# A change to a kernel

A Trainium2 kernel in Tile. Each change is traced through the code before it is run; then its result is given, and at the end why.

## The reference

~~~python
import numpy as np
import jax
import jax.numpy as jnp
def _softmax(x, axis=-1):
    return jax.nn.softmax(x, axis=axis)
def _gelu(x):
    return jax.nn.gelu(x, approximate=True)
def _silu(x):
    return jax.nn.silu(x)
def _sigmoid(x):
    return jax.nn.sigmoid(x)
def _layernorm(x, axis=-1, eps=1e-05):
    m = jnp.mean(x, axis=axis, keepdims=True)
    v = jnp.var(x, axis=axis, keepdims=True)
    return (x - m) / jnp.sqrt(v + eps)
def _scatter_add(tgt, idx, src, axis=0):
    return tgt.at[idx].add(src)
def _segment_sum(src, seg, n):
    return jax.ops.segment_sum(src, seg, n)
kernel_name = 'mk_seq_postln_d1_jaxref_r4_8a79c0'
def setup_inputs(seed: int=0):
    np.random.seed(seed)
    _w = jnp.asarray
    def _L0_attn_setup():
        import jax, jax.numpy as jnp
        import numpy as np
        from functools import partial
        B_, L_, H_, DIN_, K_, N_, R_ = (2, 512, 256, 512, 4, 16, 64)
        def _selective_scan(x, delta, A, Bm, Cm, D):
            dA = jnp.exp(jnp.einsum('bld,dn->bldn', delta, A))
            dBx = jnp.einsum('bld,bln->bldn', delta * x, Bm)
            b, l, d, n = dA.shape
            def step(z, inp):
                dA_t, dBx_t, c_t = inp
                z = dA_t * z + dBx_t
                y = jnp.einsum('bdn,bn->bd', z, c_t)
                return (z, y)
            z0 = jnp.zeros((b, d, n), x.dtype)
            _, ys = jax.lax.scan(step, z0, (jnp.moveaxis(dA, 1, 0), jnp.moveaxis(dBx, 1, 0), jnp.moveaxis(Cm, 1, 0)))
            y = jnp.moveaxis(ys, 0, 1)
            return y + x * D
        key = jax.random.key(seed)
        ks = jax.random.split(key, 9)
        s = lambda f: 1.0 / f ** 0.5
        A = jnp.tile(jnp.arange(1, N_ + 1, dtype=jnp.float32)[None, :], (DIN_, 1))
        return {'hidden_states': jax.random.normal(ks[0], (B_, L_, H_), jnp.float32), 'w_in': jax.random.normal(ks[1], (2 * DIN_, H_), jnp.float32) * s(H_), 'w_conv': jax.random.normal(ks[2], (DIN_, 1, K_), jnp.float32) * s(DIN_), 'w_xproj': jax.random.normal(ks[3], (R_ + 2 * N_, DIN_), jnp.float32) * s(DIN_), 'w_dt': jax.random.normal(ks[4], (DIN_, R_), jnp.float32) * s(R_), 'b_dt': jnp.zeros((DIN_,), jnp.float32), 'A_log': jnp.log(A), 'D': jnp.ones((DIN_,), jnp.float32), 'w_out': jax.random.normal(ks[5], (H_, DIN_), jnp.float32) * s(DIN_)}
    _L0_attn_in = _L0_attn_setup()
    def _L0_ffn_setup():
        import jax, jax.numpy as jnp
        import numpy as np
        NUM_HEADS = 16
        TOP_K = 2
        key = jax.random.key(seed)
        ks = jax.random.split(key, 5)
        B, S, D, E = (4, 512, 256, 8)
        scale = 0.02
        return {'x': jax.random.normal(ks[0], (B, S, D), dtype=jnp.float32), 'W_qkv': jax.random.normal(ks[1], (D, 3 * D), dtype=jnp.float32) * scale, 'b_qkv': jnp.zeros((3 * D,), dtype=jnp.float32), 'W_gate': jax.random.normal(ks[2], (D, E), dtype=jnp.float32) * scale, 'b_gate': jnp.zeros((E,), dtype=jnp.float32), 'W_experts': jax.random.normal(ks[3], (E, D, D), dtype=jnp.float32) * scale, 'b_experts': jnp.zeros((E, D), dtype=jnp.float32)}
    _L0_ffn_in = _L0_ffn_setup()
    _d = {'L0_attn_hidden_states': _L0_attn_in['hidden_states'], 'L0_attn_w_in': _L0_attn_in['w_in'], 'L0_attn_w_conv': _L0_attn_in['w_conv'], 'L0_attn_w_xproj': _L0_attn_in['w_xproj'], 'L0_attn_w_dt': _L0_attn_in['w_dt'], 'L0_attn_b_dt': _L0_attn_in['b_dt'], 'L0_attn_A_log': _L0_attn_in['A_log'], 'L0_attn_D': _L0_attn_in['D'], 'L0_attn_w_out': _L0_attn_in['w_out'], 'L0_ffn_W_qkv': _L0_ffn_in['W_qkv'], 'L0_ffn_b_qkv': _L0_ffn_in['b_qkv'], 'L0_ffn_W_gate': _L0_ffn_in['W_gate'], 'L0_ffn_b_gate': _L0_ffn_in['b_gate'], 'L0_ffn_W_experts': _L0_ffn_in['W_experts'], 'L0_ffn_b_experts': _L0_ffn_in['b_experts']}
    _x0 = _d['L0_attn_hidden_states']
    _d['L0_attn_hidden_states'] = jax.random.normal(jax.random.fold_in(jax.random.key(seed), 1), (8, 1024, 256), dtype=_x0.dtype)
    del _x0
    return _d
def reference(L0_attn_hidden_states, L0_attn_w_in, L0_attn_w_conv, L0_attn_w_xproj, L0_attn_w_dt, L0_attn_b_dt, L0_attn_A_log, L0_attn_D, L0_attn_w_out, L0_ffn_W_qkv, L0_ffn_b_qkv, L0_ffn_W_gate, L0_ffn_b_gate, L0_ffn_W_experts, L0_ffn_b_experts):
    def _L0_attn_ref(hidden_states, w_in, w_conv, w_xproj, w_dt, b_dt, A_log, D, w_out):
        import jax, jax.numpy as jnp
        import numpy as np
        from functools import partial
        B_, L_, H_, DIN_, K_, N_, R_ = (2, 512, 256, 512, 4, 16, 64)
        def _selective_scan(x, delta, A, Bm, Cm, D):
            dA = jnp.exp(jnp.einsum('bld,dn->bldn', delta, A))
            dBx = jnp.einsum('bld,bln->bldn', delta * x, Bm)
            b, l, d, n = dA.shape
            def step(z, inp):
                dA_t, dBx_t, c_t = inp
                z = dA_t * z + dBx_t
                y = jnp.einsum('bdn,bn->bd', z, c_t)
                return (z, y)
            z0 = jnp.zeros((b, d, n), x.dtype)
            _, ys = jax.lax.scan(step, z0, (jnp.moveaxis(dA, 1, 0), jnp.moveaxis(dBx, 1, 0), jnp.moveaxis(Cm, 1, 0)))
            y = jnp.moveaxis(ys, 0, 1)
            return y + x * D
        b, l, h = hidden_states.shape
        d_in, n = A_log.shape
        hs_res = hidden_states @ w_in.T
        hs, res = (hs_res[..., :d_in], hs_res[..., d_in:])
        xc = jnp.moveaxis(hs, 1, 2)
        xc = jax.lax.conv_general_dilated(xc, w_conv, window_strides=(1,), padding=[(K_ - 1, 0)], dimension_numbers=('NCH', 'OIH', 'NCH'), feature_group_count=d_in)
        hs = jax.nn.silu(jnp.moveaxis(xc, 1, 2))
        A = -jnp.exp(A_log)
        x_dbl = hs @ w_xproj.T
        dt, Bm, Cm = (x_dbl[..., :R_], x_dbl[..., R_:R_ + n], x_dbl[..., R_ + n:])
        delta = jax.nn.softplus(dt @ w_dt.T + b_dt)
        y = _selective_scan(hs, delta, A, Bm, Cm, D)
        y = y * jax.nn.silu(res)
        return y @ w_out.T
    def _L0_ffn_ref(x, W_qkv, b_qkv, W_gate, b_gate, W_experts, b_experts):
        import jax, jax.numpy as jnp
        import numpy as np
        NUM_HEADS = 16
        TOP_K = 2
        B, S, D = x.shape
        H = NUM_HEADS
        hd = D // H
        E = W_gate.shape[-1]
        qkv = (x @ W_qkv + b_qkv).reshape(B, S, 3, H, hd)
        q, k, v = (qkv[:, :, 0], qkv[:, :, 1], qkv[:, :, 2])
        attn = jnp.einsum('bqhd,bkhd->bhqk', q, k) / jnp.sqrt(jnp.asarray(hd, x.dtype))
        attn = jax.nn.softmax(attn, axis=-1)
        attn_out = jnp.einsum('bhqk,bkhd->bqhd', attn, v).reshape(B, S, D)
        gate = jax.nn.softmax(x @ W_gate + b_gate, axis=-1)
        top_g, top_i = jax.lax.top_k(gate, TOP_K)
        combine = jnp.sum(jax.nn.one_hot(top_i, E, dtype=x.dtype) * top_g[..., None], axis=2)
        expert_out = jnp.einsum('bsd,edf->bsef', x, W_experts) + b_experts
        moe_out = jnp.einsum('bsef,bse->bsf', expert_out, combine)
        return attn_out + moe_out
    x = L0_attn_hidden_states
    x = _layernorm(x + _L0_attn_ref(x, L0_attn_w_in, L0_attn_w_conv, L0_attn_w_xproj, L0_attn_w_dt, L0_attn_b_dt, L0_attn_A_log, L0_attn_D, L0_attn_w_out), axis=-1)
    x = _layernorm(x + _L0_ffn_ref(x, L0_ffn_W_qkv, L0_ffn_b_qkv, L0_ffn_W_gate, L0_ffn_b_gate, L0_ffn_W_experts, L0_ffn_b_experts), axis=-1)
    return x
_drawn_inputs = setup_inputs
def setup_inputs(seed=0):
    import zlib
    import numpy as np
    out = dict(_drawn_inputs(seed))
    spreads = {'L0_attn_b_dt': (0.0, 2.0),
     'L0_attn_D': (1.0, 0.6),
     'L0_ffn_b_qkv': (0.0, 0.1),
     'L0_ffn_b_gate': (0.0, 0.1),
     'L0_ffn_b_experts': (0.0, 0.329)}
    factors = {'L0_attn_w_xproj': 8.0,
     'L0_attn_w_dt': 8.0,
     'L0_attn_A_log': 28.819,
     'L0_ffn_W_qkv': 5.679}
    for name, (base, spread) in spreads.items():
        noise = np.random.default_rng([zlib.crc32(name.encode()), seed]).standard_normal(out[name].shape)
        drawn = base * np.exp(spread * noise) if base else spread * noise
        out[name] = jnp.asarray(drawn.astype(out[name].dtype))
    for name, factor in factors.items():
        out[name] = (out[name] * factor).astype(out[name].dtype)
    return out
~~~

## The kernel

This version passes the check below. Parts that the changes do not touch are left out, as marked.

~~~python
from contextlib import ExitStack
import concourse.bass as bass
import concourse.tile as tile
from concourse import mybir
from concourse._compat import with_exitstack
from concourse.masks import make_identity
F32 = mybir.dt.float32
F32R = mybir.dt.float32r
AF = mybir.ActivationFunctionType
ALU = mybir.AluOpType
AX = mybir.AxisListType
PSUM = bass.MemoryType.PSUM
DRAM = bass.MemoryType.DRAM
P = 128
H = 256
DIN = 512
NS = 16
R = 64
KC = 4
CH = DIN // P
HK = H // P
LT = 512
NH = 16
HD = 16
NE = 8
EPS = 1e-5
def step(gen):
    if gen is not None:
        next(gen, None)
def drain(gen):
    if gen is not None:
        for _ in gen:
            pass
SLOTS = """
ph1 e12 ph2 e13 ph3 e14 e15 po0
po1 po2 po3 - - pc0 pc1 -
- - - yt0 yt1 pr0 pr1 pg
- q0 q1 v0 v1 pc2 pc3 q2
- px0 px1 q3 e0 pd0 pd1 gt
- e1 bi0 e2 bi1 pd2 pd3 e3
- e4 e5 e6 - pr2 pr3 e7
- e8 e9 pt0 pt1 e10 e11 ph0
""".split()
@with_exitstack
def scan_moe_layer(
    ctx, tc, ident, x, w_in, w_conv, w_x, w_dt, b_dt, a_log, d_skip, w_out, sel, rep,
    w_gate, b_gate, w_exp, b_exp, w_qkv, b_qk, acc, qk, v,
):
    nc = tc.nc
    NB, L, _ = x.shape
    NSTEP = L // LT
    TT = LT // P
    NM, NR, ND = 4, 4, 32
    ORDER = (0, 2, 1, 3)
    wp = ctx.enter_context(tc.tile_pool(name="s_w", bufs=1))
    p1 = ctx.enter_context(tc.tile_pool(name="s_1", bufs=1))
    p2 = ctx.enter_context(tc.tile_pool(name="s_2", bufs=2))
    p4 = ctx.enter_context(tc.tile_pool(name="s_4", bufs=4))
    p5 = ctx.enter_context(tc.tile_pool(name="s_5", bufs=5))
    p6 = ctx.enter_context(tc.tile_pool(name="s_6", bufs=6))
    ps_y = ctx.enter_context(tc.tile_pool(name="s_psy", bufs=1, space=PSUM))
    ps_a = ctx.enter_context(tc.tile_pool(name="s_psa", bufs=3, space=PSUM))
    ps_b = ctx.enter_context(tc.tile_pool(name="s_psb", bufs=1, space=PSUM))
    ps_m = ctx.enter_context(tc.tile_pool(name="s_psm", bufs=3, space=PSUM))
    dp = ctx.enter_context(tc.tile_pool(name="s_dram", bufs=2, space=DRAM))
    steps = [(b, s) for b in range(NB) for s in range(NSTEP)]
    NSTEPS, QUADS = len(steps), CH * 4
    K = NSTEPS * QUADS
    work = [{} for _ in steps]
    quads = {}
    def load_x(i, tag):
        b, s = steps[i]
        pool = p1 if tag == "xp" else p2
        t = work[i][tag] = pool.tile([P, TT, H], F32, tag=tag, name=f"{tag}_{b}_{s}")
        nc.sync.dma_start(t, x[b, s * LT : (s + 1) * LT, :].rearrange("(t p) h -> p t h", p=P))
    load_x(0, "xp")
    wi = wp.tile([P, HK, 2 * DIN], F32, name="wi")
    nc.sync.dma_start(wi, w_in.rearrange("(k p) d -> p k d", p=P))
    wc = wp.tile([P, CH, NR], F32, name="wc")
    nc.sync.dma_start(wc, w_conv)
    sl = wp.tile([P, ND], F32, name="sl")
    nc.sync.dma_start(sl, sel)
    wx = wp.tile([P, CH, R + 48], F32, name="wx")
    nc.vector.memset(wx, 0.0)
    wxr = w_x.rearrange("(c p) r -> p c r", p=P)
    nc.sync.dma_start(wx[:, :, 0 : R + NS], wxr[:, :, 0 : R + NS])
    nc.sync.dma_start(wx[:, :, R + 32 : R + 48], wxr[:, :, R + NS : R + 2 * NS])
    wd = wp.tile([R, DIN], F32, name="wd")
    nc.sync.dma_start(wd, w_dt)
    bd = wp.tile([P, CH], F32, name="bd")
    nc.sync.dma_start(bd, b_dt)
    dd = wp.tile([P, CH], F32, name="dd")
    nc.sync.dma_start(dd, d_skip)
    am = wp.tile([P, CH, 4, NR], F32, name="am")
    nc.sync.dma_start(am.rearrange("p c g r -> p (c g r)"), a_log)
    wo = wp.tile([P, CH, H], F32, name="wo")
    nc.sync.dma_start(wo, w_out.rearrange("(c p) h -> p c h", p=P))
    rp = wp.tile([R + NS, 2, P], F32, name="rp")
    nc.sync.dma_start(rp[R : R + NS].rearrange("n g p -> n (g p)"), rep)
    cw = wp.tile([P, CH, NR, ND], F32, name="cw")
    for c in range(CH):
        for r in range(NR):
            nc.vector.tensor_scalar_mul(cw[:, c, r, :], sl, wc[:, c, r : r + 1])
    amf = am.rearrange("p c g r -> p (c g r)")
    nc.scalar.activation(amf, amf, AF.Exp)
    nc.vector.tensor_scalar_mul(amf, amf, -1.0)
    dg = wp.tile([P, CH, P], F32, name="dg")
    for c in range(CH):
        nc.vector.tensor_scalar_mul(dg[:, c, :], ident, dd[:, c : c + 1])
    half = wp.tile([P, TT], F32, name="half")
    nc.gpsimd.memset(half, -0.5)
    zero = wp.tile([P, KC - 1], F32, name="zero")
    nc.gpsimd.memset(zero, 0.0)
    wg = wp.tile([P, HK, NE], F32, name="wg")
    nc.sync.dma_start(wg, w_gate.rearrange("(k p) e -> p k e", p=P))
    bg = wp.tile([1, NE], F32, name="bg")
    nc.sync.dma_start(bg, b_gate.unsqueeze(0))
    one = wp.tile([1, P], F32, name="one")
    nc.gpsimd.memset(one, 1.0)
    be = rp[0:NE].rearrange("n g p -> n (g p)")
    nc.sync.dma_start(be, b_exp)
    wr = wp.tile([P, HK, 3 * H], F32, name="wr")
    nc.sync.dma_start(wr, w_qkv.rearrange("(k p) f -> p k f", p=P))
    bqk = wp.tile([P, 2, HK], F32, name="bqk")
    nc.sync.dma_start(bqk, b_qk)
    lower = wp.tile([P, NE, NE], F32, name="lower")
    nc.gpsimd.memset(lower, 1.0)
    nc.gpsimd.affine_select(
        out=lower, in_=lower, compare_op=ALU.is_gt, fill=0.0, base=0,
        pattern=[[1, NE], [-1, NE]], channel_multiplier=0,
    )
    state = wp.tile([P, CH, 4, NR], F32, name="state")
    def bank(name):
        return ps_m.tile([P, LT], F32, tag="mm", name=name)
    def transposed(name, xt, k):
        pt = bank(name)
        for t in range(TT):
            nc.tensor.transpose(pt[:, t * P : (t + 1) * P], xt[:, t, k * P : (k + 1) * P], ident)
        return pt
    def unit_pt(i, k):
        o = work[i]
        pt = transposed(f"pt_{i}_{k}", o["xp"], k)
        if k == 0:
            o["xT"] = p1.tile([P, HK, LT], F32, tag="xT", name=f"xT_{i}")
        yield 2, lambda: nc.scalar.copy(o["xT"][:, k, :], pt)
    def project(name, i, col):
        pr = bank(name)
        for k in range(HK):
            nc.tensor.matmul(pr, wi[:, k, col : col + P], work[i]["xT"][:, k, :], start=(k == 0), stop=(k == HK - 1))
        return pr
    def load_taps(i, c):
        b, s = steps[i]
        t = work[i]["hx", c] = p2.tile([P, NR, LT], F32, tag="hx", name=f"hx_{i}_{c}")
        src = work[i]["hd", c].rearrange("(r d) t -> d r t", d=ND)
        for k in range(KC):
            nc.sync.dma_start(t[ND * k : ND * k + ND], src[:, :, s * LT + k : s * LT + k + LT])
    def unit_ph(i, c):
        b, s = steps[i]
        o = work[i]
        ph = project(f"ph_{i}_{c}", i, c * P)
        hd = work[i - 1]["hd", c] if s else dp.tile([P, KC - 1 + L], F32, tag=f"hd{c}", name=f"hd_{b}_{c}")
        o["hd", c] = hd
        def read():
            hs = p4.tile([P, LT], F32, tag="st", name=f"hs_{i}_{c}")
            nc.scalar.copy(hs, ph)
            if s == 0:
                nc.sync.dma_start(hd[:, 0 : KC - 1], zero)
            nc.sync.dma_start(hd[:, KC - 1 + s * LT : KC - 1 + (s + 1) * LT], hs)
            if c < 2:
                load_taps(i, c)
        yield 2, read
    def unit_pc(i, c):
        o = work[i]
        pc = o["pc", c] = bank(f"pc_{i}_{c}")
# ... lines 175 to 179 left out
        def read():
            for d in (c - 1, c):
                o["u", d] = p6.tile([P, LT], F32, tag="u", name=f"u_{i}_{d}")
                nc.scalar.activation(o["u", d], o.pop(("pc", d)), AF.Silu)
        if c % 2:
            yield 2, read
    def unit_px(i, j):
# ... lines 187 to 189 left out
        px = o["px"]
        for c in (2 * j, 2 * j + 1):
            nc.tensor.matmul(px[: R + 48, :], wx[:, c, :], o["u", c], start=(c == 0), stop=(c == CH - 1))
        def read():
            xd = o["xd"] = p2.tile([R + 48, LT], F32, tag="xd", name=f"xd_{i}")
            nc.scalar.copy(xd, px[: R + 48, :])
            bc = o["bc"] = dp.tile([2, NS, LT], F32, tag="bc", name=f"bc_{i}")
            for a in range(2):
                nc.sync.dma_start(bc[a], xd[R + 32 * a : R + 32 * a + NS, :])
        if j:
            yield 2, read
    def unit_pd(i, c):
        o = work[i]
        pd = o["pd", c] = bank(f"pd_{i}_{c}")
        nc.tensor.matmul(pd, wd[:, c * P : (c + 1) * P], o["xd"][0:R, :], start=True, stop=True)
        def read():
            for d in (c - 1, c):
                du = p2.tile([P, 2, LT], F32, tag="du", name=f"du_{i}_{d}")
                nc.scalar.activation(du[:, 0, :], o.pop(("pd", d)), AF.Softplus, bias=bd[:, d : d + 1])
                nc.gpsimd.tensor_mul(du[:, 1, :], du[:, 0, :], o["u", d])
                dl = o["dl", d] = dp.tile([P, 2, LT], F32, tag=f"dl{d}", name=f"dl_{i}_{d}")
                nc.sync.dma_start(dl, du)
        if c % 2:
            yield 2, read
    def unit_pr(i, c):
        o = work[i]
        o["pr", c] = project(f"pr_{i}_{c}", i, DIN + c * P)
        if c == 0:
            o["g"] = p2.tile([P, CH, LT], F32, tag="g", name=f"g_{i}")
        def read():
            for d in (c - 1, c):
                nc.scalar.activation(o["g"][:, d, :], o.pop(("pr", d)), AF.Silu)
        if c % 2:
            yield 2, read
    def unit_po(i, t):
        o = work[i]
        xt = o["xf"]
        if t == 0:
            for key, shape in (("mv", [P, TT, 2]), ("rs", [P, TT]), ("nm", [P, TT])):
                o[key] = p1.tile(shape, F32, tag=f"ln_{key}", name=f"{key}_s{i}")
# ... lines 230 to 235 left out
        def read():
            nc.vector.tensor_add(xt[:, t, :], po[:, 0:H], xt[:, t, :])
            st = p2.tile([P, 6], F32, tag="ln_st", name=f"st_s{i}_{t}")
            nc.vector.bn_stats(st, xt[:, t, :])
            nc.vector.bn_aggr(mv[:, t, :], st)
        def scale():
            nc.gpsimd.tensor_scalar_add(rs, mv[:, :, 1], EPS)
            nc.gpsimd.tensor_tensor(rs, rs, half, ALU.pow)
            nc.gpsimd.tensor_mul(nm, mv[:, :, 0], rs)
            nc.gpsimd.tensor_scalar_mul(nm, nm, -1.0)
        def apply():
            for j in (t - 1, t):
                nc.scalar.activation(xt[:, j, :], xt[:, j, :], AF.Identity, bias=nm[:, j : j + 1], scale=rs[:, j : j + 1])
        yield 2, read
        if t == TT - 1:
            yield 2, scale
        if t % 2:
            yield 9 - t // 2, apply
    def unit_yt(i, k):
        b, s = steps[i]
        o = work[i]
        pt = transposed(f"yt_{i}_{k}", o["xf"], k)
        if k == 0:
            o["yT"] = p1.tile([P, HK, LT], F32, tag="yT", name=f"yT_{i}")
        def read():
            nc.scalar.copy(o["yT"][:, k, :], pt)
        yield 2, read
    def unit_q(i, n):
        b, s = steps[i]
        o = work[i]
        c, a = divmod(n, 2)
        pq = bank(f"pq_{i}_{n}")
        for k in range(HK):
            nc.tensor.matmul(
                pq, wr[:, k, a * H + c * P : a * H + (c + 1) * P], o["yT"][:, k, :], start=(k == 0), stop=(k == HK - 1)
            )
        def read():
            hi = p4.tile([P, LT], F32R, tag="st", name=f"hi_{i}_{n}")
            lo = p4.tile([P, LT], F32R, tag="st", name=f"lo_{i}_{n}")
            bias = bqk[:, a, c : c + 1]
            nc.scalar.activation(hi, pq, AF.Identity, bias=bias)
            nc.vector.scalar_tensor_tensor(lo, pq, bias, hi.bitcast(F32), ALU.add, ALU.subtract)
            for j, t in ((0, hi), (1, lo)):
                nc.sync.dma_start(qk[b][c][a, :, j, s * LT : (s + 1) * LT], t.bitcast(F32))
        yield 2, read
    def unit_v(i, t2):
        b, s = steps[i]
        o = work[i]
        pv = bank(f"pv_{i}_{t2}")
        for j in range(2):
            t = 2 * t2 + j
            for k in range(HK):
                nc.tensor.matmul(
                    pv[:, j * H : (j + 1) * H], o["yT"][:, k, t * P : (t + 1) * P], wr[:, k, 2 * H :],
                    start=(k == 0), stop=(k == HK - 1),
                )
        def read():
            t = p4.tile([P, LT], F32, tag="st", name=f"v_{i}_{t2}")
            nc.scalar.copy(t, pv)
            rows = slice(s * LT + 2 * t2 * P, s * LT + 2 * (t2 + 1) * P)
            nc.sync.dma_start(
                v[b][rows, :].rearrange("(t p) h -> p t h", p=P), t.rearrange("p (t h) -> p t h", t=2)
            )
        yield 2, read
    def unit_pg(i, _):
        o = work[i]
        pg = bank(f"pg_{i}")[:, 0 : TT * NE].rearrange("p (t e) -> p t e", e=NE)
        for t in range(TT):
            for k in range(HK):
                nc.tensor.matmul(
                    pg[:, t, :], o["yT"][:, k, t * P : (t + 1) * P], wg[:, k, :], start=(k == 0), stop=False
                )
            nc.tensor.matmul(pg[:, t, :], one, bg, start=False, stop=True)
        full = [P, TT, NE, NE]
        lg = p1.tile([P, TT, NE], F32, tag="lg", name=f"lg_{i}")
        mx = p1.tile([P, TT], F32, tag="gmx", name=f"gmx_{i}")
        ex = p1.tile([P, TT, NE], F32, tag="gex", name=f"gex_{i}")
        sm = p1.tile([P, TT, 1], F32, tag="gsm", name=f"gsm_{i}")
        pairs = p1.tile([P, 2] + full[1:], F32, tag="gp", name=f"gp_{i}")
        gt, eq = pairs[:, 0], pairs[:, 1]
        rk = p1.tile([P, TT, NE], F32, tag="grk", name=f"grk_{i}")
        cb = o["cb"] = p1.tile([P, TT, NE], F32, tag="gcb", name=f"gcb_{i}")
        def logits():
            nc.scalar.copy(lg, pg)
            nc.vector.tensor_reduce(mx, pg, AX.X, ALU.max, negate=True)
        def compare():
            for t in range(TT):
                nc.scalar.activation(ex[:, t, :], pg[:, t, :], AF.Exp, bias=mx[:, t : t + 1], accum_out=sm[:, t, :])
            other = lg.unsqueeze(2).to_broadcast(full)
            own = pg.unsqueeze(3).to_broadcast(full)
            nc.vector.tensor_tensor(gt, other, own, ALU.is_gt)
            nc.vector.tensor_tensor(eq, other, own, ALU.is_equal)
        def ties():
            nc.vector.reciprocal(sm, sm)
            nc.gpsimd.tensor_mul(eq, eq, lower.unsqueeze(1).to_broadcast(full))
            nc.gpsimd.tensor_add(gt, gt, eq)
        def rank():
            nc.vector.tensor_reduce(rk, gt, AX.X, ALU.add)
        def chosen():
            nc.gpsimd.tensor_scalar(rk, rk, 1.5, None, ALU.is_lt)
            nc.gpsimd.tensor_mul(ex, ex, sm.to_broadcast([P, TT, NE]))
            nc.gpsimd.tensor_mul(cb, rk, ex)
        yield 2, logits
# ... lines 339 to 342 left out
    def unit_gt(i, _):
        o = work[i]
        pc = bank(f"pgt_{i}")
        for t in range(TT):
            nc.tensor.matmul(pc[:NE, t * P : (t + 1) * P], o["cb"][:, t, :], ident, start=True, stop=True)
        def read():
            o["cT"] = p1.tile([NE, LT], F32, tag="gp", name=f"gcT_{i}")
            nc.scalar.copy(o["cT"], pc[:NE, :])
        yield 2, read
    def unit_bi(i, t2):
        o = work[i]
        pe = bank(f"pbi_{i}_{t2}").rearrange("p (e f) -> p e f", e=2)
        for j in range(2):
            t = 2 * t2 + j
            nc.tensor.matmul(pe[:, j, :], o["cT"][:, t * P : (t + 1) * P], be, start=True, stop=True)
        xt = o["xf"][:, 2 * t2 : 2 * t2 + 2, :]
        yield 2, lambda: nc.vector.tensor_add(xt, pe, xt)
    weights = {}
    def load_experts(e2):
        t = weights[e2] = p2.tile([P, HK, 2, H], F32, tag="we", name=f"we_{e2}")
        for k in range(HK):
            nc.sync.dma_start(
                t[:, k], w_exp[2 * e2 : 2 * e2 + 2, k * P : (k + 1) * P, :].rearrange("e p f -> p e f")
            )
    def unit_e(i, n):
        b, s = steps[i]
        o = work[i]
        e2, t = divmod(n, TT)
        xt = o["xf"]
        if t == 0:
            load_experts((e2 + 1) % (NE // 2))
        pe = bank(f"pe_{i}_{n}")
        for k in range(HK):
            nc.tensor.matmul(
                pe, o["yT"][:, k, t * P : (t + 1) * P], weights[e2][:, k].rearrange("p e f -> p (e f)"),
                start=(k == 0), stop=(k == HK - 1),
            )
        def read():
            for j in range(2):
                e = 2 * e2 + j
                nc.vector.scalar_tensor_tensor(
                    xt[:, t, :], pe[:, j * H : (j + 1) * H], o["cb"][:, t, e : e + 1], xt[:, t, :], ALU.mult, ALU.add
                )
            if n == 2 * NE - 1:
                nc.sync.dma_start(acc[b][s * LT : (s + 1) * LT, :].rearrange("(t p) h -> p t h", p=P), xt)
        yield 2, read
    ahead = {"pt": unit_pt, "ph": unit_ph, "pc": unit_pc, "px": unit_px, "pd": unit_pd, "pr": unit_pr}
    behind = {
        "po": unit_po, "yt": unit_yt, "pg": unit_pg, "gt": unit_gt, "bi": unit_bi, "e": unit_e,
        "q": unit_q, "v": unit_v,
    }
    due = {}
    def slot(t):
        i, j = divmod(t, len(SLOTS))
        if j == 8 and 0 < i + 2 < NSTEPS:
            load_x(i + 2, "xp")
        if j == 2 and 0 < i <= NSTEPS:
            load_x(i - 1, "xf")
        for read in due.pop(t, ()):
            read()
        name = SLOTS[j].rstrip("0123456789")
        n = int(SLOTS[j][len(name) :] or 0)
        reads = ()
        if name in ahead:
            m = i + 2 if name in ("pt", "ph") and j >= 56 else i + 1
            if 0 <= m < NSTEPS:
                reads = ahead[name](m, n)
        elif name in behind:
            m = i - 2 if name == "e" and j < 16 else i - 1
            if 0 <= m < NSTEPS:
                reads = behind[name](m, n)
        for later, read in reads:
            due.setdefault(t + later, []).append(read)
    def place(k):
        i, cj = divmod(k, QUADS)
        c, j = divmod(cj, 4)
        return i, c, ORDER[j], work[i]
    def copy_b(k):
        i, c, g, o = place(k)
        pb = quads["b", k] = ps_b.tile([P, LT], F32, tag="pb", name=f"pb_{k}")
        nc.tensor.matmul(pb, rp[R : R + NS, g, :], o["xd"][R : R + NS, :], start=True, stop=True)
    def load_bc(i, g):
        o = work[i]
        for a, tag in ((0, "bt"), (1, "ct")):
            if a == 1 or g > 1:
                t = o[tag, g] = p1.tile([P, LT], F32, tag=f"{tag}{g}", name=f"{tag}_{i}_{g}")
                for m in range(NM):
                    row = o["bc"][a, 4 * m + g : 4 * m + g + 1]
                    nc.sync.dma_start(t[ND * m : ND * m + ND], row.to_broadcast([ND, LT]))
    def load_chunk(i, c):
        t = work[i]["ex", c] = p2.tile([P, NR, 2, LT], F32, tag="ex", name=f"ex_{i}_{c}")
        src = work[i].pop(("dl", c)).rearrange("(r d) a t -> d r (a t)", d=ND)
        for m in range(NM):
            nc.sync.dma_start(t[ND * m : ND * m + ND].rearrange("d r a t -> d r (a t)"), src)
    def exp(n):
        k, r = divmod(n, NR)
        if k >= K:
            return
        i, c, g, o = place(k)
        da = quads[k, r] = ps_a.tile([P, LT], F32, tag="da", name=f"da_{n}")
        nc.scalar.activation(da, o["ex", c][:, r, 0, :], AF.Exp, scale=am[:, c, g, r : r + 1])
    def times_b(k):
        if k >= K:
            return
        i, c, g, o = place(k)
        t = quads[k] = p5.tile([P, NR, LT], F32, tag="dz", name=f"dz_{k}")
        full = [P, NR, LT]
        if g < 2:
            nc.vector.tensor_mul(t, o["ex", c][:, :, 1, :], quads.pop(("b", k)).unsqueeze(1).to_broadcast(full))
        else:
            nc.gpsimd.tensor_mul(t, o["ex", c][:, :, 1, :], o["bt", g].unsqueeze(1).to_broadcast(full))
    def times_c(k):
        i, c, g, o = place(k)
        t = quads[k]
        nc.gpsimd.tensor_mul(t, t, o["ct", g].unsqueeze(1).to_broadcast([P, NR, LT]))
    def sum_states(k):
        i, c, g, o = place(k)
        if g == ORDER[0]:
            y = o["y"] = ps_y.tile([P, LT], F32, tag="y", name=f"y_{i}_{c}")
            nc.tensor.matmul(y, dg[:, c, :], o.pop(("u", c)), start=True, stop=True)
        y, t = o["y"], quads.pop(k)
        for r in range(NR):
            nc.tensor.matmul(
                y[ND * r : ND * r + ND, :], sl, t[:, r, :], start=False, stop=True, skip_group_check=True
            )
    def gate(k):
        i, c, g, o = place(k)
        if g == ORDER[-1]:
            nc.vector.tensor_mul(o["g"][:, c, :], o["y"], o["g"][:, c, :])
    eng = mybir.EngineType
    with tc.manual_schedule(engines={eng.PE, eng.Activation, eng.DVE, eng.Pool}):
        for t in range(-len(SLOTS) - 8, 0):
            slot(t)
        load_chunk(0, 0)
        for g in ORDER:
            load_bc(0, g)
        load_chunk(0, 1)
        load_experts(0)
        copy_b(0)
        times_b(0)
        copy_b(2)
        times_b(1)
        exp(0)
        exp(1)
        for k in range(K + 2):
            i, cj = divmod(k, QUADS)
            if cj > 12 and i + 1 < NSTEPS:
                load_bc(i + 1, ORDER[cj - 13])
            if cj == 0 and 0 < i < NSTEPS:
                load_bc(i, ORDER[3])
            for r in range(NR):
                if k < K:
                    _, c, g, _ = place(k)
                    da, t = quads.pop((k, r)), quads[k]
                    nc.vector.tensor_tensor_scan(
                        t[:, r, :], da, t[:, r, :],
                        0.0 if steps[i][1] == 0 else state[:, c, g, r : r + 1], ALU.mult, ALU.add,
                    )
                    exp(NR * k + r + 2)
                if r == 0 and 0 <= k - 2 < K:
                    sum_states(k - 2)
                if r == 1:
                    times_b(k + 2)
                    if cj % 4 == 3 and k // 4 + 2 < CH * NSTEPS:
                        load_chunk(*divmod(k // 4 + 2, CH))
                if r == 2 and 0 <= k - 2 < K:
                    gate(k - 2)
                if r == 3:
                    if k % 2 == 0 and k + 4 < K:
                        copy_b(k + 4)
                    if k < K:
                        if steps[i][1] + 1 < NSTEP:
                            nc.scalar.copy(state[:, c, g, :], quads[k][:, :, LT - 1])
                        times_c(k)
                slot(NR * k + r)
        for t in range(NR * (K + 2), len(SLOTS) * (NSTEPS + 1) + 18):
            slot(t)
@with_exitstack
def attention_layer(ctx, tc, ident, acc_in, qk, v, b_v, out):
    nc = tc.nc
    NB = len(acc_in)
    S = acc_in[0].shape[0]
    NT = S // P
    QB = 512
    NQ = S // QB
    TQ = QB // P
    NP = NH // 2
    HC = P // HD
    KS = 4 * HD
    RING = 3
    LEAD = 24
    TILES = 2 * NT
    PIECES = 18
    VW = HD + 1
    wp = ctx.enter_context(tc.tile_pool(name="a_w", bufs=1))
    p1 = ctx.enter_context(tc.tile_pool(name="a_1", bufs=1))
    p2 = ctx.enter_context(tc.tile_pool(name="a_2", bufs=2))
    p5 = ctx.enter_context(tc.tile_pool(name="a_5", bufs=5))
    ps_s = ctx.enter_context(tc.tile_pool(name="a_pss", bufs=3, space=PSUM))
    ps_a = ctx.enter_context(tc.tile_pool(name="a_psa", bufs=1, space=PSUM))
    ps_m = ctx.enter_context(tc.tile_pool(name="a_psm", bufs=1, space=PSUM))
    bv = wp.tile([P, H], F32, name="bv")
    nc.sync.dma_start(bv, b_v.partition_broadcast(P))
    half = wp.tile([P, NT], F32, name="ahalf")
    nc.gpsimd.memset(half, -0.5)
    vaug = []
    for i in range(2):
        t = wp.tile([P, NT, NH * VW + 32 - VW], F32, name=f"vaug{i}")
# ... lines 551 to 553 left out
    for i in range(RING):
        qmx.append(wp.tile([P, S], F32R, name=f"qmx{i}"))
        kmx.append(wp.tile([P, S], F32R, name=f"kmx{i}"))
        qst.append(wp.tile([KS + 2, 2, S], F32R, name=f"qst{i}"))
        t = wp.tile([KS + 2, 2, S], F32R, name=f"kst{i}")
        nc.gpsimd.memset(t[KS : KS + 2].bitcast(F32), 1.0)
        kst.append(t)
    def load_batch(b, o):
        acc = o["acc"] = p2.tile([P, NT, H], F32, tag="acc", name=f"acc_{b}")
        nc.sync.dma_start(acc, acc_in[b].rearrange("(t p) h -> p t h", p=P))
        vs = p1.tile([P, NT, H], F32, tag="vs", name=f"vs_{b}")
        nc.sync.dma_start(vs, v[b].rearrange("(t p) h -> p t h", p=P))
        va = o["v"] = vaug[b % 2]
        for t in range(NT):
            nc.gpsimd.tensor_add(
                va[:, t, 0 : NH * VW].rearrange("p (h d) -> p h d", d=VW)[:, :, 0:HD],
                vs[:, t, :].rearrange("p (h d) -> p h d", d=HD), bv.rearrange("p (h d) -> p h d", d=HD),
            )
    pairs = [(b, p) for b in range(NB) for p in range(NP)]
    work = [{} for _ in range(NB)]
    def load_rows(i, a, h, n, t):
        b, p = pairs[i]
        c, r = divmod(2 * p, HC)
        rows = qk[b][c][a, HD * (r + h) : HD * (r + h + n)]
        for j in range(2):
            if a == 0:
                nc.sync.dma_start(t[j::2], rows.rearrange("d i s -> (d i) s"))
            else:
                for l in range(2):
                    nc.sync.dma_start(t[2 * l + j :: 4], rows[:, j, :])
    def load_max(i):
        if i < len(pairs):
            for a, t in ((0, qmx[i % RING]), (1, kmx[i % RING])):
                load_rows(i, a, 0, 2, t.bitcast(F32))
    def load_pair(i):
        if i < len(pairs):
            for a, t in ((0, qst[i % RING]), (1, kst[i % RING])):
                for hh in range(2):
                    load_rows(i, a, hh, 1, t[0:KS, hh, :].bitcast(F32))
    def maxima():
        def insert(i, mn):
            pt = ps_m.tile([P, P], F32, tag="mm", name=f"pm_{i}")
            nc.tensor.transpose(pt[:TILES, :], mn, ident)
            mr = p2.tile([TILES, 2, P], F32R, tag="mr", name=f"mr_{i}")
            nc.scalar.copy(mr[:, 0, :], pt[:TILES, :])
            nc.vector.tensor_sub(mr[:, 1, :], pt[:TILES, :], mr[:, 0, :].bitcast(F32))
            for hh in range(2):
                for l in range(2):
                    nc.sync.dma_start(
                        qst[i % RING][KS + l : KS + l + 1, hh, :].bitcast(F32),
                        mr[hh * NT : (hh + 1) * NT, l, :].bitcast(F32),
                    )
        mn = None
        for i, (b, p) in enumerate(pairs):
            qt_, kt_ = qmx[i % RING], kmx[i % RING]
            mh = p2.tile([P, 2, NT, NQ], F32, tag="mh", name=f"mh_{b}_{p}")
            for t in range(NT):
                for kh in range(NQ):
                    s = ps_s.tile([P, 2, QB], F32, tag="s", name=f"sm_{b}_{p}_{t}_{kh}")
# ... lines 613 to 622 left out
            mn = p2.tile([P, TILES], F32, tag="mn", name=f"mn_{b}_{p}")
# ... lines 624 to 629 left out
    def score(n):
        i, m = divmod(n, TILES)
        kt, hh = divmod(m, 2)
        qt_, kt_ = qst[i % RING], kst[i % RING]
        s = ps_s.tile([P, S], F32, tag="s", name=f"sc_{i}_{kt}_{hh}")
        for q in range(NQ):
            cols = slice(q * QB, (q + 1) * QB)
            nc.tensor.matmul(s[:, cols], kt_[:, hh, kt * P : (kt + 1) * P], qt_[:, hh, cols], start=True, stop=True)
        e = live[n] = p5.tile([P, S], F32, tag="es", name=f"es_{i}_{kt}_{hh}")
        nc.scalar.activation(e, s, AF.Exp, scale=HD**-0.5)
        if m == TILES - 1:
            load_pair(i + RING)
    def weigh(n):
# ... lines 643 to 646 left out
        if kt == 0:
            live["av"] = ps_a.tile([P, QB], F32, tag="av", name=f"av_{i}")
# ... lines 649 to 657 left out
        if kt == NT - 1:
            avs = live["avs"] = p2.tile([P, QB], F32, tag="avs", name=f"avs_{i}")
            nc.scalar.copy(avs, av)
    def collect(i):
        b, p = pairs[i]
        avs, acc = live.pop("avs"), work[b]["acc"]
        pt = ps_m.tile([P, TQ, NQ, 2, 32], F32, tag="mm", name=f"pa_{i}")
# ... lines 665 to 668 left out
        rc = p2.tile([P, TQ, NQ, 2, 1], F32, tag="rc", name=f"rc_{i}")
        nc.vector.reciprocal(rc, pt[:, :, :, :, HD : HD + 1])
        ot = p2.tile([P, NQ, TQ, 2, HD], F32, tag="ot", name=f"ot_{i}")
# ... lines 672 to 677 left out
    def normalize(b):
        acc = work[b]["acc"]
        mv = p2.tile([P, NT, 2], F32, tag="ln_mv", name=f"mv_a{b}")
        yield
        for t in range(NT):
            st = p2.tile([P, 6], F32, tag="ln_st", name=f"st_a{b}_{t}")
# ... lines 684 to 686 left out
        rs = p2.tile([P, NT], F32, tag="ln_rs", name=f"rs_a{b}")
# ... lines 688 to 701 left out
    ALL = TILES * len(pairs)
    PER = TILES * NP
    eng = mybir.EngineType
    with tc.manual_schedule(engines={eng.PE, eng.Activation, eng.DVE, eng.Pool}):
        mx = maxima()
# ... lines 707 to 714 left out
        for n in range(ALL + 7):
# ... lines 716 to 724 left out
            done = (n - 6) // TILES - 1
            if (n - 6) % TILES == 0 and 0 <= done < len(pairs):
                collect(done)
                if done % NP == NP - 1:
                    gens.insert(0, normalize(done // NP))
            elif gens and due >= 1.0:
                due = min(due - 1.0, 0.5)
                if next(gens[0], gens) is gens:
# ... lines 733 to 736 left out
def tile_kernel(
    ctx: ExitStack, tc, x, w_in, w_conv, w_x, w_dt, b_dt, a_log, d_skip, w_out, sel, rep,
    w_qkv, b_qk, b_v, w_gate, b_gate, w_exp, b_exp, out,
):
    nc = tc.nc
    cpool = ctx.enter_context(tc.tile_pool(name="const", bufs=1))
    dpool = ctx.enter_context(tc.tile_pool(name="x2", bufs=1, space=DRAM))
    ident = cpool.tile([P, P], F32, name="ident")
    make_identity(nc, ident)
    NB, L, _ = x.shape
    acc = [dpool.tile([L, H], F32, tag=f"acc_{b}", name=f"acc_d{b}") for b in range(NB)]
    qk = [
        [dpool.tile([2, P, 2, L], F32, tag=f"qk_{b}_{c}", name=f"qk_{b}_{c}") for c in range(HK)] for b in range(NB)
    ]
    v = [dpool.tile([L, H], F32, tag=f"v_{b}", name=f"v_d{b}") for b in range(NB)]
    scan_moe_layer(
        tc, ident, x, w_in, w_conv, w_x, w_dt, b_dt, a_log, d_skip, w_out, sel, rep,
        w_gate, b_gate, w_exp, b_exp, w_qkv, b_qk, acc, qk, v,
    )
    attention_layer(tc, ident, acc, qk, v, b_v, out)
def kernel(**inputs):
    import numpy as np
    import concourse.bacc as bacc
    from concourse.bass_utils import run_bass_kernel_spmd
    i = {k.removeprefix("L0_attn_").removeprefix("L0_ffn_"): np.asarray(v) for k, v in inputs.items()}
    b_qkv = i["b_qkv"]
    laid = {
        "x": i["hidden_states"],
        "w_in": i["w_in"].T,
        "w_conv": i["w_conv"].reshape(CH, 4, 32, KC).transpose(3, 2, 0, 1).reshape(P, CH, 4),
        "w_x": i["w_xproj"].T,
        "w_dt": i["w_dt"].T,
        "b_dt": i["b_dt"].reshape(CH, P).T,
        "a_log": i["A_log"].reshape(CH, 4, 32, 4, 4).transpose(3, 2, 0, 4, 1).reshape(P, CH * 16),
        "d_skip": i["D"].reshape(CH, P).T,
        "w_out": i["w_out"].T,
        "sel": np.tile(np.eye(32, dtype=np.float32), (4, 1)),
        "rep": np.repeat(np.eye(NS, dtype=np.float32).reshape(NS, 4, 4)[:, :, :2].transpose(0, 2, 1), 32, axis=2).reshape(NS, 2 * P),
        "w_qkv": i["W_qkv"],
        "b_qk": b_qkv[: 2 * H].reshape(2, H // P, P).transpose(2, 0, 1),
        "b_v": b_qkv[2 * H :],
        "w_gate": i["W_gate"],
# ... lines 779 to 784 left out
    for name, a in laid.items():
        a = np.ascontiguousarray(a)
        arrays[f"in_{name}"] = a
        args.append(nc.dram_tensor(f"in_{name}", a.shape, mybir.dt.from_np(a.dtype), kind="ExternalInput").ap())
    out = nc.dram_tensor("out_0", laid["x"].shape, F32, kind="ExternalOutput").ap()
# ... lines 790 to 794 left out
~~~

## The check

Each version is built for the chip and then run in the instruction-level simulator with its race detector on. The run must end, and the outputs must be finite and agree with the reference within bounds. A version can fail by a data race, a semaphore race, a deadlock, NaN or inf, wrong values, a read of memory that it has not written, or a refusal by the build. The simulator fills memory that was never written with NaN and refuses most reads of bytes that still belong to an earlier tile. Tile gives a tile its slot at its first write; tiles of one tag take their slots in the order in which the code first writes them, while other ready work may be reordered; a deadlock over slots is found when the kernel is built.

## Change 1, to the kernel above

~~~diff
--- before.py
+++ after.py
@@ -32,18 +32,18 @@
         for _ in gen:
             pass
 SLOTS = """
-ph1 e12 ph2 e13 ph3 e14 e15 po0
-po1 po2 po3 - - pc0 pc1 -
-- - - yt0 yt1 pr0 pr1 pg
-- q0 q1 v0 v1 pc2 pc3 q2
-- px0 px1 q3 e0 pd0 pd1 gt
-- e1 bi0 e2 bi1 pd2 pd3 e3
-- e4 e5 e6 - pr2 pr3 e7
-- e8 e9 pt0 pt1 e10 e11 ph0
+ph1 e10 ph2 e11 ph3 e12 - po0
+po1 po2 po3 e13 - pc0 pc1 e14
+- e15 - yt0 yt1 pr0 pr1 pg
+- q0 v0 q1 - pc2 pc3 e0
+- px0 px1 v1 q2 pd0 pd1 -
+- q3 gt e1 - pd2 pd3 e2
+- e3 bi0 e4 bi1 pr2 pr3 e5
+- e6 e7 - e8 - e9 ph0
 """.split()
 @with_exitstack
 def scan_moe_layer(
-    ctx, tc, ident, x, w_in, w_conv, w_x, w_dt, b_dt, a_log, d_skip, w_out, sel, rep,
+    ctx, tc, ident, x, x_t, w_in, w_conv, w_x, w_dt, b_dt, a_log, d_skip, w_out, sel,
     w_gate, b_gate, w_exp, b_exp, w_qkv, b_qk, acc, qk, v,
 ):
     nc = tc.nc
@@ -68,18 +68,23 @@
     K = NSTEPS * QUADS
     work = [{} for _ in steps]
     quads = {}
-    def load_x(i, tag):
+    def load_x(i):
         b, s = steps[i]
-        pool = p1 if tag == "xp" else p2
-        t = work[i][tag] = pool.tile([P, TT, H], F32, tag=tag, name=f"{tag}_{b}_{s}")
+        t = work[i]["xf"] = p2.tile([P, TT, H], F32, tag="xf", name=f"xf_{b}_{s}")
         nc.sync.dma_start(t, x[b, s * LT : (s + 1) * LT, :].rearrange("(t p) h -> p t h", p=P))
-    load_x(0, "xp")
+    def load_xt(i):
+        b, s = steps[i]
+        t = work[i]["xT"] = p1.tile([P, HK, LT], F32, tag="xT", name=f"xT_{b}_{s}")
+        nc.sync.dma_start(t, x_t[b, :, s * LT : (s + 1) * LT].rearrange("(k p) t -> p k t", p=P))
     wi = wp.tile([P, HK, 2 * DIN], F32, name="wi")
-    nc.sync.dma_start(wi, w_in.rearrange("(k p) d -> p k d", p=P))
+    wir = w_in.rearrange("(k p) d -> p k d", p=P)
+    load_xt(0)
+    nc.sync.dma_start(wi[:, :, 0:DIN], wir[:, :, 0:DIN])
     wc = wp.tile([P, CH, NR], F32, name="wc")
     nc.sync.dma_start(wc, w_conv)
     sl = wp.tile([P, ND], F32, name="sl")
     nc.sync.dma_start(sl, sel)
+    nc.sync.dma_start(wi[:, :, DIN:], wir[:, :, DIN:])
     wx = wp.tile([P, CH, R + 48], F32, name="wx")
     nc.vector.memset(wx, 0.0)
     wxr = w_x.rearrange("(c p) r -> p c r", p=P)
@@ -95,8 +100,6 @@
     nc.sync.dma_start(am.rearrange("p c g r -> p (c g r)"), a_log)
     wo = wp.tile([P, CH, H], F32, name="wo")
     nc.sync.dma_start(wo, w_out.rearrange("(c p) h -> p c h", p=P))
-    rp = wp.tile([R + NS, 2, P], F32, name="rp")
-    nc.sync.dma_start(rp[R : R + NS].rearrange("n g p -> n (g p)"), rep)
     cw = wp.tile([P, CH, NR, ND], F32, name="cw")
     for c in range(CH):
         for r in range(NR):
@@ -117,7 +120,7 @@
     nc.sync.dma_start(bg, b_gate.unsqueeze(0))
     one = wp.tile([1, P], F32, name="one")
     nc.gpsimd.memset(one, 1.0)
-    be = rp[0:NE].rearrange("n g p -> n (g p)")
+    be = wp.tile([NE, H], F32, name="be")
     nc.sync.dma_start(be, b_exp)
     wr = wp.tile([P, HK, 3 * H], F32, name="wr")
     nc.sync.dma_start(wr, w_qkv.rearrange("(k p) f -> p k f", p=P))
@@ -132,17 +135,6 @@
     state = wp.tile([P, CH, 4, NR], F32, name="state")
     def bank(name):
         return ps_m.tile([P, LT], F32, tag="mm", name=name)
-    def transposed(name, xt, k):
-        pt = bank(name)
-        for t in range(TT):
-            nc.tensor.transpose(pt[:, t * P : (t + 1) * P], xt[:, t, k * P : (k + 1) * P], ident)
-        return pt
-    def unit_pt(i, k):
-        o = work[i]
-        pt = transposed(f"pt_{i}_{k}", o["xp"], k)
-        if k == 0:
-            o["xT"] = p1.tile([P, HK, LT], F32, tag="xT", name=f"xT_{i}")
-        yield 2, lambda: nc.scalar.copy(o["xT"][:, k, :], pt)
     def project(name, i, col):
         pr = bank(name)
         for k in range(HK):
@@ -254,7 +246,9 @@
     def unit_yt(i, k):
         b, s = steps[i]
         o = work[i]
-        pt = transposed(f"yt_{i}_{k}", o["xf"], k)
+        pt = bank(f"yt_{i}_{k}")
+        for t in range(TT):
+            nc.tensor.transpose(pt[:, t * P : (t + 1) * P], o["xf"][:, t, k * P : (k + 1) * P], ident)
         if k == 0:
             o["yT"] = p1.tile([P, HK, LT], F32, tag="yT", name=f"yT_{i}")
         def read():
@@ -265,19 +259,21 @@
         o = work[i]
         c, a = divmod(n, 2)
         pq = bank(f"pq_{i}_{n}")
+        hi = p4.tile([P, LT], F32R, tag="st", name=f"hi_{i}_{n}")
+        lo = p4.tile([P, LT], F32R, tag="st", name=f"lo_{i}_{n}")
+        bias = bqk[:, a, c : c + 1]
         for k in range(HK):
             nc.tensor.matmul(
                 pq, wr[:, k, a * H + c * P : a * H + (c + 1) * P], o["yT"][:, k, :], start=(k == 0), stop=(k == HK - 1)
             )
         def read():
-            hi = p4.tile([P, LT], F32R, tag="st", name=f"hi_{i}_{n}")
-            lo = p4.tile([P, LT], F32R, tag="st", name=f"lo_{i}_{n}")
-            bias = bqk[:, a, c : c + 1]
             nc.scalar.activation(hi, pq, AF.Identity, bias=bias)
+        def rest():
             nc.vector.scalar_tensor_tensor(lo, pq, bias, hi.bitcast(F32), ALU.add, ALU.subtract)
             for j, t in ((0, hi), (1, lo)):
                 nc.sync.dma_start(qk[b][c][a, :, j, s * LT : (s + 1) * LT], t.bitcast(F32))
         yield 2, read
+        yield 3, rest
     def unit_v(i, t2):
         b, s = steps[i]
         o = work[i]
@@ -316,8 +312,8 @@
         rk = p1.tile([P, TT, NE], F32, tag="grk", name=f"grk_{i}")
         cb = o["cb"] = p1.tile([P, TT, NE], F32, tag="gcb", name=f"gcb_{i}")
         def logits():
+            nc.vector.tensor_reduce(mx, pg, AX.X, ALU.max, negate=True)
             nc.scalar.copy(lg, pg)
-            nc.vector.tensor_reduce(mx, pg, AX.X, ALU.max, negate=True)
         def compare():
             for t in range(TT):
                 nc.scalar.activation(ex[:, t, :], pg[:, t, :], AF.Exp, bias=mx[:, t : t + 1], accum_out=sm[:, t, :])
@@ -386,7 +382,7 @@
             if n == 2 * NE - 1:
                 nc.sync.dma_start(acc[b][s * LT : (s + 1) * LT, :].rearrange("(t p) h -> p t h", p=P), xt)
         yield 2, read
-    ahead = {"pt": unit_pt, "ph": unit_ph, "pc": unit_pc, "px": unit_px, "pd": unit_pd, "pr": unit_pr}
+    ahead = {"ph": unit_ph, "pc": unit_pc, "px": unit_px, "pd": unit_pd, "pr": unit_pr}
     behind = {
         "po": unit_po, "yt": unit_yt, "pg": unit_pg, "gt": unit_gt, "bi": unit_bi, "e": unit_e,
         "q": unit_q, "v": unit_v,
@@ -394,25 +390,26 @@
     due = {}
     def slot(t):
         i, j = divmod(t, len(SLOTS))
-        if j == 8 and 0 < i + 2 < NSTEPS:
-            load_x(i + 2, "xp")
+        if j == 56 and 0 < i + 2 < NSTEPS:
+            load_xt(i + 2)
         if j == 2 and 0 < i <= NSTEPS:
-            load_x(i - 1, "xf")
+            load_x(i - 1)
         for read in due.pop(t, ()):
             read()
         name = SLOTS[j].rstrip("0123456789")
         n = int(SLOTS[j][len(name) :] or 0)
         reads = ()
         if name in ahead:
-            m = i + 2 if name in ("pt", "ph") and j >= 56 else i + 1
+            m = i + 2 if j >= 56 else i + 1
             if 0 <= m < NSTEPS:
                 reads = ahead[name](m, n)
         elif name in behind:
-            m = i - 2 if name == "e" and j < 16 else i - 1
+            m = i - 2 if name == "e" and j < 24 else i - 1
             if 0 <= m < NSTEPS:
                 reads = behind[name](m, n)
         for later, read in reads:
             due.setdefault(t + later, []).append(read)
+    LOADS = ((11, 0, 0), (13, 0, 2), (13, 1, 0), (14, 0, 1), (14, 1, 1), (15, 1, 2))
     def place(k):
         i, cj = divmod(k, QUADS)
         c, j = divmod(cj, 4)
@@ -420,15 +417,14 @@
     def copy_b(k):
         i, c, g, o = place(k)
         pb = quads["b", k] = ps_b.tile([P, LT], F32, tag="pb", name=f"pb_{k}")
-        nc.tensor.matmul(pb, rp[R : R + NS, g, :], o["xd"][R : R + NS, :], start=True, stop=True)
-    def load_bc(i, g):
-        o = work[i]
-        for a, tag in ((0, "bt"), (1, "ct")):
-            if a == 1 or g > 1:
-                t = o[tag, g] = p1.tile([P, LT], F32, tag=f"{tag}{g}", name=f"{tag}_{i}_{g}")
-                for m in range(NM):
-                    row = o["bc"][a, 4 * m + g : 4 * m + g + 1]
-                    nc.sync.dma_start(t[ND * m : ND * m + ND], row.to_broadcast([ND, LT]))
+        nc.scalar.copy(pb, o["bt", g])
+    def load_bc(i, a, g):
+        o = work[i]
+        tag = ("bt", "ct")[a]
+        t = o[tag, g] = p1.tile([P, LT], F32, tag=f"{tag}{g}", name=f"{tag}_{i}_{g}")
+        for m in range(NM):
+            row = o["bc"][a, 4 * m + g : 4 * m + g + 1]
+            nc.sync.dma_start(t[ND * m : ND * m + ND], row.to_broadcast([ND, LT]))
     def load_chunk(i, c):
         t = work[i]["ex", c] = p2.tile([P, NR, 2, LT], F32, tag="ex", name=f"ex_{i}_{c}")
         src = work[i].pop(("dl", c)).rearrange("(r d) a t -> d r (a t)", d=ND)
@@ -475,21 +471,26 @@
             slot(t)
         load_chunk(0, 0)
         for g in ORDER:
-            load_bc(0, g)
+            load_bc(0, 0, g)
+        for g in ORDER:
+            load_bc(0, 1, g)
         load_chunk(0, 1)
         load_experts(0)
         copy_b(0)
         times_b(0)
+        times_b(1)
         copy_b(2)
-        times_b(1)
         exp(0)
         exp(1)
         for k in range(K + 2):
             i, cj = divmod(k, QUADS)
-            if cj > 12 and i + 1 < NSTEPS:
-                load_bc(i + 1, ORDER[cj - 13])
+            if i + 1 < NSTEPS:
+                for at, a, j in LOADS:
+                    if cj == at:
+                        load_bc(i + 1, a, ORDER[j])
             if cj == 0 and 0 < i < NSTEPS:
-                load_bc(i, ORDER[3])
+                for a in range(2):
+                    load_bc(i, a, ORDER[3])
             for r in range(NR):
                 if k < K:
                     _, c, g, _ = place(k)
@@ -508,11 +509,11 @@
                 if r == 2 and 0 <= k - 2 < K:
                     gate(k - 2)
                 if r == 3:
-                    if k % 2 == 0 and k + 4 < K:
-                        copy_b(k + 4)
+                    if k % 2 and k + 3 < K:
+                        copy_b(k + 3)
                     if k < K:
                         if steps[i][1] + 1 < NSTEP:
-                            nc.scalar.copy(state[:, c, g, :], quads[k][:, :, LT - 1])
+                            nc.gpsimd.tensor_copy(state[:, c, g, :], quads[k][:, :, LT - 1])
                         times_c(k)
                 slot(NR * k + r)
         for t in range(NR * (K + 2), len(SLOTS) * (NSTEPS + 1) + 18):
@@ -735,7 +736,7 @@
             drain(gens.pop(0))
 @with_exitstack
 def tile_kernel(
-    ctx: ExitStack, tc, x, w_in, w_conv, w_x, w_dt, b_dt, a_log, d_skip, w_out, sel, rep,
+    ctx: ExitStack, tc, x, x_t, w_in, w_conv, w_x, w_dt, b_dt, a_log, d_skip, w_out, sel,
     w_qkv, b_qk, b_v, w_gate, b_gate, w_exp, b_exp, out,
 ):
     nc = tc.nc
@@ -750,7 +751,7 @@
     ]
     v = [dpool.tile([L, H], F32, tag=f"v_{b}", name=f"v_d{b}") for b in range(NB)]
     scan_moe_layer(
-        tc, ident, x, w_in, w_conv, w_x, w_dt, b_dt, a_log, d_skip, w_out, sel, rep,
+        tc, ident, x, x_t, w_in, w_conv, w_x, w_dt, b_dt, a_log, d_skip, w_out, sel,
         w_gate, b_gate, w_exp, b_exp, w_qkv, b_qk, acc, qk, v,
     )
     attention_layer(tc, ident, acc, qk, v, b_v, out)
@@ -762,6 +763,7 @@
     b_qkv = i["b_qkv"]
     laid = {
         "x": i["hidden_states"],
+        "x_t": i["hidden_states"].transpose(0, 2, 1),
         "w_in": i["w_in"].T,
         "w_conv": i["w_conv"].reshape(CH, 4, 32, KC).transpose(3, 2, 0, 1).reshape(P, CH, 4),
         "w_x": i["w_xproj"].T,
@@ -771,7 +773,6 @@
         "d_skip": i["D"].reshape(CH, P).T,
         "w_out": i["w_out"].T,
         "sel": np.tile(np.eye(32, dtype=np.float32), (4, 1)),
-        "rep": np.repeat(np.eye(NS, dtype=np.float32).reshape(NS, 4, 4)[:, :, :2].transpose(0, 2, 1), 32, axis=2).reshape(NS, 2 * P),
         "w_qkv": i["W_qkv"],
         "b_qk": b_qkv[: 2 * H].reshape(2, H // P, P).transpose(2, 0, 1),
         "b_v": b_qkv[2 * H :],
~~~

### Trace

1. Diff, in order.
   - `SLOTS` is rearranged: `pt0 pt1` go and the `e`, `q`, `v`, `gt`, `bi` units move. This touches tag `mm` (3 PSUM banks).
   - `load_xt` fills `xT` (pool `p1`) from a new input `x_t`; tag `xp` goes.
   - `wi` is loaded in two halves.
   - `rp` goes and `be` becomes its own tile.
   - `unit_pt` goes and `unit_yt` is inlined.
   - `unit_q` splits its read: `hi` at +2, `lo` and the stores at +3 (tag `st`).
   - `logits` swaps its two reads of `pg`.
   - `slot`: `load_xt` at j 56, `ahead` by `j >= 56`, and `e` shifted by `j < 24`.
   - `copy_b` becomes a ScalarE copy `bt` -> `pb`. `load_bc` takes one table at a time, on `LOADS`.
   - The state copy moves to GpSimd.
   - Host arrays: `x_t` in, `rep` out.

2. Slot positions, counted from 0: ph1 0, e10 1, ph2 2, e11 3, ph3 4, e12 5, po0 to po3 7-10, e13 11, pc0 13, pc1 14, e14 15, e15 17, yt 19-20, pr 21-22, pg 23, q0 25, v0 26, q1 27, pc2 29, pc3 30, e0 31, px 33-34, v1 35, q2 36, pd 37-38, q3 41, gt 42, e1 43, pd 45-46, e2 47, e3 49, bi0 50, e4 51, bi1 52, pr2 53, pr3 54, e5 55, e6 57, e7 58, e8 60, e9 62, ph0 63. There are 64 names, and `NR * QUADS` = 64.

3. Can tag `mm` deadlock with three banks? It cannot if a bank's third successor is first written no earlier than the bank's last read; due reads run before the unit of the same slot.
   - q0 is held to 28 and its third successor pc2 is at 29. q1 is held to 30, with e0 at 31. q2 is held to 39, with q3 at 41. q3 is held to 44, with pd2 at 45.
   - The pairs: pr0 to 24, q0 25; pc2 to 32, px0 33; px to 36, pd0 37; pd2 to 48, e3 49; pr2 to 56, e6 57.
   - Across the wrap: e7 to 60, ph0 63; ph0 to 65, ph2 66; po0 to 73, po3 74; pc0 to 80, e15 81.
   - `pg` is held until `compare`, whose delay is left out. Its third successor was v0 at 27 and is now q1 at 27, so the requirement is identical.

   No cycle on the visible lines.

4. Is `xT` overwritten too early? `load_xt(i + 2)` runs at j 56, while the last reader of `xT(i + 1)` is pr3 at 54. The first reader of the new tile is ph0 at 63 with `m = i + 2`, and ph1 in the next block has `m = i + 1`, which is the same step. Step 0 comes from `load_xt(0)`, and the `0 < i + 2` guard keeps it from being loaded twice. Its layout [channel in P, k, time] matches what the old transposes gave.

5. Tag `st`: tiles are now named at slot 25, but slots go by first write: hi0 27, lo0 28, v0 28, hi1 29, lo1 30. lo1 is the fifth, and hi0's store is issued at 28 ahead of it. Later ones are sparser. `pq` is read by ScalarE and then VectorE; `lo` depends on `hi`, so the order holds by data.

6. `copy_b` and `load_bc`.
   - Even k has g 0 or 1. `copy_b(4)` is at k=1 r=3, `times_b(4)` at k=2 r=1, and the single `pb` was last read by `times_b(2)` at k=0 r=1.
   - Is each `bt` or `ct` replaced after its last reader? bt0 loads at cj 11, with last `copy_b(12)` at cj 9 and next use at cj 13 r=3. bt1 loads at 13, last used at 11, next at 15. bt2 loads at 14, last used at 11, next at 15. bt3 loads at cj 0, last used at 13, next at cj 1.
   - ct0, ct2 and ct1 load at 13, 14, 15, after uses at 12, 13, 14. ct3 loads at cj 0, after 15.
   - `bc` of the next step is written at slot 36, which is cj 9.

   ScalarE writing fp32 to PSUM is legal by the Trainium skill's PSUM page. Each load precedes its first reader.

7. Expert weights: e4 loads set 2 after e3's use of set 0, e8 loads set 3 after e7, and e12 loads set 0 after e11. Two buffers suffice. e0 moves from 36 to 31, so its read of `cb` falls at 33; the delay of `chosen` is in the left-out lines of `unit_pg`, so that distance cannot be judged.

8. The remaining small hunks.
   - `po3` scales at 12, and `apply` runs at 17 and 18, before yt0 at 19. e15 at 17 reads the old `yT`, whose replacement is first written at 21.
   - `be` starts at partition 0, like `cT`.
   - GpSimd reads `quads[k]` and `state`, both SBUF, before its own in-place `times_c`.
   - SBUF per partition: -4096 (`xp`), -1024 (`rp`), +1024 (`be`), +4096 (bt0, bt1), so no growth.

9. Does the tail still reach every unit and its read? The closing loop, unchanged, is `range(NR * (K + 2), len(SLOTS) * (NSTEPS + 1) + 18)`. With x (8, 1024, 256), NSTEP = 2, NSTEPS = 16 and K = 256, so t runs from 1032 to 64 * 17 + 17 = 1105.
   - The last step is m = 15. Its e0 to e9 run in block 16, and e10 to e15 in block 17, by `m = i - 2 if name == "e" and j < 24`.
   - e14 is at t = 1088 + 15 = 1103, and its read is due at 1105, which runs.
   - e15 is at t = 1088 + 17 = 1105, the final iteration. Its `yield 2, read` goes into `due[1107]`.
   - No `slot(1107)` is ever called, and nothing after the loop empties `due`; the next printed line is the decorator of `attention_layer`.
   - In the old table e15 sat at j 6 and its read at 8, well inside 18.

10. What the lost read did: it added experts 6 and 7 for the last token tile, and under `if n == 2 * NE - 1` it issued the only store `acc[b][s * LT : (s + 1) * LT, :]`. For step 15, b = 7 and s = 1, so rows 512 to 1023 of `acc_d7` get no writer. That tile has its own tag in a bufs=1 DRAM pool, so no other code fills those bytes. Earlier steps are unaffected: their e15 read falls at slot 19 of a block that runs in full.

11. The reader: `load_batch` does `nc.sync.dma_start(acc, acc_in[b].rearrange(...))` over all 1024 rows, and for b = 7 it takes the 512 unwritten rows. The simulator's fill there is NaN, which the residual and the final normalisation would carry into `out` if that read went through. The fault is certain on every schedule, because the instructions are absent.

12. Weighing: steps 3 to 8 leave no fault on printed lines, with one distance hidden (`chosen`). Step 9 gives a certain omission. Its first consequence is the DMA read of DRAM rows never written; NaN in the output is the sequel if that read goes through. The forecast is failure by an unwritten read, with NaN as the neighbouring way it could be reported.

Verdict before the run: it reads memory that it has not written, or goes out of bounds (chance of passing: 4 in 100).

### Result

The version produced NaN or inf.

~~~text
NonfiniteError: acc_d7_72 has 131072 nan elements, 50%
~~~

## Trying a fix

Steps 9 and 10 found it: `acc_d7_72` is the tile of b = 7, and 131072 = 512 * 256 elements, 50% of 1024 * 256, are step 15's rows without a store. The closing loop has to reach slot 1107, so its bound needs 20 in place of 18.

~~~diff
--- before.py
+++ after.py
@@ -517,5 +517,5 @@
                         times_c(k)
                 slot(NR * k + r)
-        for t in range(NR * (K + 2), len(SLOTS) * (NSTEPS + 1) + 18):
+        for t in range(NR * (K + 2), len(SLOTS) * (NSTEPS + 1) + 20):
             slot(t)
 @with_exitstack
~~~

The loop now ends at t = 1107, where the last read adds experts 6 and 7 and stores the rows. Slot 1106 is empty, and slot 1107 names `yt0` with m = 16, which fails `m < NSTEPS`, so no unit is added. No tile is added either. What remains is the left-out delay of `chosen` against e0's read at 33, and any wrong values that the NaN hid. Chance of passing: 90 in 100.

The patched version passed the check.

The pass confirms that ending the loop at 1107 lets the last read and its store be issued, and no further fault showed in the simulator; the patched version was not run on a chip. The patch cures the fault and gives up no part of the change: it adds two slots that start no unit. Emptying `due` after the loop would do as well. The forecast's doubt about `chosen` rested on left-out lines.

## Why change 1 failed

The deciding rule comes from the code: a read filed at t + 2 happens only if `slot(t + 2)` is called. Before the change `e15` stood at index 6, so the last step filed its read at 64 * 17 + 8 = 1096, within the same loop bound.

A chip would be harmed too (not run): by the code, the store is absent from the program, so attention would take whatever bytes DRAM held for half of batch 7.

The trace in hindsight. Steps 9 and 10 decided it and hold: the read that no slot reaches, and the only store that goes with it.

Step 12 is false in its words "The forecast is failure by an unwritten read", and the verdict with it: the check reported NaN, the kind that step 12 held to be only the neighbouring one. Its words "NaN in the output is the sequel" are left open, since the message names NaN in `acc_d7` and not in `out`. That the first consequence is the read of the unwritten rows is not refuted by the message.

Step 7 left the delay of `chosen` open, since it stands in left-out lines; the patched version passes with the same table, so no failure arises there in the simulator.

Step 8 is false in its words "GpSimd reads `quads[k]` and `state`": the new `nc.gpsimd.tensor_copy` reads `quads[k]` and writes `state`. Nothing in the failure turns on it.

To carry over. When a static slot table is rearranged, recompute the last iteration of the loop that drains it: the latest slot at which a deferred read of the last step falls due must still be visited, or the reads left over must be run after the loop.
